# A change to a kernel

A Trainium2 kernel in raw Bass. Each change is traced through the code before it is run; then its result is given, and at the end why.

## The inputs

From the reference program:

~~~python
kernel_name = 'mk_xattn_ffn_d1_seqx_r8_1e18ba'
~~~

The reference program's inputs, by name, type and shape:

~~~text
x: float32 [4, 512, 128]
ctx_768: float32 [4, 77, 96]
L0_xattn_Wq: float32 [128, 128]
L0_xattn_bq: float32 [128]
L0_xattn_Wkv: float32 [256, 96]
L0_xattn_bkv: float32 [256]
L0_xattn_Wo: float32 [128, 128]
L0_xattn_bo: float32 [128]
L0_ffn_gate_w: float32 [8, 128]
L0_ffn_wg: float32 [8, 512, 128]
L0_ffn_wu: float32 [8, 512, 128]
L0_ffn_wd: float32 [8, 128, 512]
~~~

## The kernel

This version passes the check below. Parts that the changes do not touch are left out, as marked.

~~~python
from contextlib import ExitStack
import concourse.bass as bass
from concourse import mybir
ALU = mybir.AluOpType
ACT = mybir.ActivationFunctionType
F32 = mybir.dt.float32
F32R = mybir.dt.float32r
BF16 = mybir.dt.bfloat16
U32 = mybir.dt.uint32
X = mybir.AxisListType.X
P = 128
B, L, D = 4, 512, 128
LT = L // P
NT = B * LT
M, C = 77, 96
H, DH = 16, 8
G = 4
QD = H // G
E, I, TOPK = 8, 512, 2
IC = I // P
EPS = 1e-5
SCALE = float(DH) ** -0.5
ROW_HI, ROW_LO, ROW_KLO, ROW_MAX = 0, 8, 16, 24
SPAN = B * L + P
TILES = B * L * TOPK // P + E - 1
DUMMY = TILES - B * L * TOPK // P
ROWW = D + 2
RET = B * L * TOPK
LAST = TILES - 1
WARM = 24
def xattn_moe(nc, x, ctxT, wq, bq, wk, wv, wo, bo, gateT, wgu, wd, low, out):
    xg = nc.dram_tensor("xg", (E * SPAN + DUMMY * P, ROWW), F32, kind="Internal").ap()
    yr = nc.dram_tensor("yr", (RET + P, D), F32, kind="Internal").ap()
    with ExitStack() as ctx:
        def sb(name, shape, dt=F32):
            return ctx.enter_context(nc.sbuf_tensor(name, shape, dt))
        def sem(name):
            return ctx.enter_context(nc.semaphore(name))
        tok = sb("tok", [P, 3, B, LT, D])
        xa, xn, xb = tok[:, 0], tok[:, 1], tok[:, 2]
        ctxT_s = sb("ctxT_s", [C + 1, B * M])
        wq_s = sb("wq_s", [D, QD, P])
        bq_s = sb("bq_s", [P, QD])
        wk_s = sb("wk_s", [C + 1, QD, P])
        wv_s = sb("wv_s", [C + 1, D])
        wo_s = sb("wo_s", [D, D])
        bo_s = sb("bo_s", [P, D])
        gateT_s = sb("gateT_s", [D, E])
        wgu_s = sb("wgu_s", [D, E, 2 * I])
        wd_s = sb("wd_s", [P, E, IC * D])
        ident = sb("ident", [P, P])
        before = sb("before", [P, P], BF16)
        ones = sb("ones", [P, P], BF16)
        negpow = sb("negpow", [P, LT])
        low_rows = sb("low_rows", [P, 2])
        q_lo, k_lo = low_rows[:, 0:1], low_rows[:, 1:2]
        lane = sb("lane", [P, E])
        ret_row = sb("ret_row", [P, NT, TOPK])
        stat = sb("stat", [P, LT, 6])
        mv1 = sb("mv1", [P, B, LT, 2])
        ve1 = sb("ve1", [P, B, LT])
        rstd1 = sb("rstd1", [P, B, LT])
        xnT = sb("xnT", [D, 2, L])
        qt = sb("qt", [P, 2, L])
        qr = sb("qr", [P, 2, L], F32R)
        qs = sb("qs", [P, 2, QD, L], F32R)
        kr = sb("kr", [P, QD, B * M], F32R)
        ks = sb("ks", [P, QD, B, G, M], F32R)
        vp = sb("vp", [M, B, 2, 2, G, 32])
        nmx = sb("nmx", [P, 2, LT, G, QD])
        nmp = sb("nmp", [P, 2, LT, 2, G * QD], F32R)
        nmT = sb("nmT", [2 * H, 2, L], F32R)
        ER = 4
        ex = sb("ex", [M, ER, 2, L])
# ... lines 75 to 78 left out
        x2 = sb("x2", [P, B, LT, D])
        stat2 = sb("stat2", [P, LT, 6])
        mv2 = sb("mv2", [P, LT, 2])
        ve2 = sb("ve2", [P, LT])
        rstd2 = sb("rstd2", [P, LT])
        xs = sb("xs", [P, NT, TOPK, ROWW])
        yb = xs[:].rearrange("p t k w -> p (t k w)")[:, 0:NT * TOPK * D].rearrange("p (t k d) -> p t k d", k=TOPK, d=D)
        x2T = sb("x2T", [D, L])
        lg = sb("lg", [P, LT, E])
        top = sb("top", [P, LT, 8])
        topi = sb("topi", [P, LT, 8], U32)
        topf = sb("topf", [P, LT, TOPK])
        pick = sb("pick", [P, TOPK, LT, E])
# ... lines 92 to 112 left out
        blkf = sb("blkf", [1, TILES])
        tile_expert = sb("tile_expert", [1, TILES], U32)
        tile_block = sb("tile_block", [1, TILES], U32)
        pad_at = sb("pad_at", [1, E], U32)
        padrow = sb("padrow", [P, ROWW])
        warm = sb("warm", [P, 1])
        xt = tok[:, 0].rearrange("p b t d -> p (b t d)")[:, 0:2 * ROWW].rearrange("p (n w) -> p n w", n=2)
        eT = tok[:, 1, 0, 0:2]
        ysb = tok[:, 2, 0, 0:2]
        meta = sb("meta", [P, TILES, 2])
        sg, hid, hT = qt, osb, xnT
        ridx = sb("ridx", [P, 2], U32)
        work = [ctx.enter_context(nc.psum_tensor(f"work{n}", [P, 512], F32)) for n in range(3)]
        opv = ctx.enter_context(nc.psum_tensor("opv", [P, 512], F32))
        st = ctx.enter_context(nc.psum_tensor("st", [P, G, 512], F32))
        hT_bank = [opv, work[2]]
        s_x = [sem(f"s_xin{b}") for b in range(B)]
        s_wk = sem("s_wk"); s_wq = sem("s_wq"); s_wvo = sem("s_wvo"); s_moew = sem("s_moew")
        s_id = sem("s_id"); s_cst = sem("s_cst"); s_pool = sem("s_pool")
        s_dve = sem("s_dve")
        s_stat1 = sem("s_stat1"); s_rstd1 = sem("s_rstd1"); s_xn = sem("s_xn"); s_xb = sem("s_xb")
        s_kps = sem("s_kps"); s_kr = sem("s_kr"); s_ksr = sem("s_ksr"); s_kz = sem("s_kz")
        s_ks = sem("s_ks"); s_ks2 = sem("s_ks2")
        s_vps = sem("s_vps"); s_vp = sem("s_vp")
# ... lines 137 to 140 left out
        s_s = sem("s_s"); s_e = sem("s_e"); s_pv = sem("s_pv"); s_osb = sem("s_osb")
# ... lines 142 to 144 left out
        s_g = sem("s_g"); s_lg = sem("s_lg"); s_gap = sem("s_gap"); s_gexp = sem("s_gexp"); s_prob = sem("s_prob")
        s_chosen = sem("s_chosen"); s_rk = sem("s_rk"); s_pos = sem("s_pos"); s_row = sem("s_row")
        s_disp = sem("s_disp"); s_out = sem("s_out")
        s_warm = sem("s_warm"); s_pad = sem("s_pad"); s_padw = sem("s_padw"); s_tab = sem("s_tab")
        s_ld = [sem(f"s_ld{n}") for n in range(2)]
        s_meta = sem("s_meta")
        s_t = sem("s_t"); s_eT = sem("s_eT"); s_gate = sem("s_gate"); s_up = sem("s_up")
        s_silu = sem("s_silu"); s_hid = sem("s_hid"); s_h = sem("s_h"); s_hT = sem("s_hT")
        s_d = sem("s_d"); s_y = sem("s_y")
        s_ret = [sem(f"s_ret{n}") for n in range(2)]
        s_yb = [sem(f"s_yb{n}") for n in range(B)]
        s_fin = sem("s_fin")
        PAIRS, EARLY = H // 2, 3
        def to_scores(b):
            return ([("X", b)] + [("Q", b, i) for i in range(QD)] +
                    [("R", b, lt, i) for lt in range(LT) for i in range(QD)] + [("T", b)])
        def from_values(b):
            return [[("O", b, 0)], [("O", b, 1)], [("A", b)], [("W", b)], [], [("Y", b)], [("G", b)], [("K", b)]]
        steps = [("M", 0), ("KP", 0), ("N", 0), ("KP", 1), ("KB", 0), ("KP", 2), ("KB", 1), ("KP", 3), ("KB", 2)]
        first = to_scores(0)
        steps += first[:2] + [("KB", 3)] + first[2:9] + [("M", 1)] + first[9:13] + [("N", 1)] + first[13:] + [("VP", 0)]
        queue = []
        for n in range(B * PAIRS + 1):
# ... lines 168 to 176 left out
            if n:
                steps.append(("V", (n - 1) // PAIRS, (n - 1) % PAIRS))
            if n < 2 * PAIRS and n % PAIRS == 1:
                steps.append(("M", n // PAIRS + 2))
            if n < 2 * PAIRS and n % PAIRS == 3:
                steps.append(("N", n // PAIRS + 2))
            if b and n < B * PAIRS:
                steps += from_values(b - 1)[j]
        steps += sum(from_values(B - 1), [])
        reader = {"X": (s_xnT, lambda b: b + 1), "Q": (s_qt, lambda b, i: QD * b + i + 1),
                  "R": (s_mx, lambda b, lt, i: NT * b + QD * lt + i + 1), "T": (s_nm, lambda b: b + 1),
                  "O": (s_an, lambda b, h: 2 * b + h + 1), "A": (s_anT, lambda b: b + 1),
                  "W": (s_x2, lambda b: b + 1), "Y": (s_x2T, lambda b: b + 1),
                  "G": (s_lg, lambda b: b + 1), "K": (s_pos, lambda b: b + 1)}
        uses = [s for s in steps if s[0] in reader]
        turn = {s: n for n, s in enumerate(uses)}
        def claim(eng, s):
            n = turn[s]
            if n >= 3:
                who, value = reader[uses[n - 3][0]]
                eng.wait_ge(who, value(*uses[n - 3][1:]))
            return work[n % 3]
        FIRST, STOP = 4, LAST
        assert (STOP - FIRST) % 2 == 0
        def pipeline(eng, step):
            for t in range(-1, FIRST):
                step(t, t)
            with eng.Fori(0, (STOP - FIRST) // 2) as i:
                for c in range(2):
                    step(2 * i + FIRST + c, FIRST + c)
            for t in range(STOP, LAST + 3):
                step(t, t)
        def at_least(eng, s, value):
            if not isinstance(value, int) or value > 0:
                eng.wait_ge(s, value)
        block = ctx.enter_context(nc.Block())
        @block.sync
        def _(sp):
            def load_x(b):
                sp.dma_start(xa[:, b], x[b].rearrange("(t p) d -> p t d", p=P)).then_inc(s_x[b], 16)
            load_x(0)
            for dst, src in ((ctxT_s, ctxT), (wk_s, wk), (low_rows, low)):
                sp.dma_start(dst[:], src).then_inc(s_wk, 16)
            for dst, src in ((wq_s, wq), (bq_s, bq)):
                sp.dma_start(dst[:], src).then_inc(s_wq, 16)
            for b in range(1, B):
                load_x(b)
            for dst, src in ((wv_s, wv), (wo_s, wo), (bo_s, bo), (gateT_s, gateT)):
                sp.dma_start(dst[:], src).then_inc(s_wvo, 16)
            for e in range(E):
                sp.dma_start(wgu_s[:, e, :], wgu[e]).then_inc(s_moew, 16)
                sp.dma_start(wd_s[:, e, :], wd[e]).then_inc(s_moew, 16)
            sp.wait_ge(s_pad, 1)
            sp.dma_start(xg[E * SPAN:E * SPAN + P * DUMMY, :].rearrange("(n p) w -> p n w", p=P),
                         padrow[:, None, :].to_broadcast([P, DUMMY, ROWW])).then_inc(s_padw, 16)
            for b in range(B):
                sp.wait_ge(s_nm, b + 1)
                for n in range(2):
                    sp.dma_start(qs[ROW_MAX + n:P:32, b % 2, :, :].bitcast(F32),
                                 nmT[H * n:H * n + H, b % 2, :].bitcast(F32)).then_inc(s_nmd[b % 2], 16)
            sp.wait_ge(s_tab, 1)
            for e in range(0, E, 2):
                at = sp.value_load(pad_at[0:1, e:e + 1], min_val=e * SPAN, max_val=e * SPAN + B * L)
                sp.dma_start(xg[bass.ds(at, P), :], padrow[:]).then_inc(s_padw, 16)
            sp.wait_ge(s_padw, 16 * (E + 1))
            sp.wait_ge(s_disp, 16 * NT * TOPK)
            blocks = xg.rearrange("(n p) w -> n p w", p=P)
            def load(t, c):
                blk = sp.value_load(tile_block[0:1, bass.ds(t, 1)], min_val=0, max_val=E * SPAN // P + DUMMY - 1)
                at_least(sp, s_t, t - 1)
                at_least(sp, s_meta, t - 1)
                sp.dma_start(xt[:, c % 2, :],
                             blocks[bass.ds(blk, 1)].rearrange("a p w -> (a p) w")).then_inc(s_ld[c % 2], 16)
            load(0, 0)
            load(1, 1)
            with sp.Fori(1, (TILES - 1) // 2) as i:
                for c in range(2):
                    load(2 * i + c, 2 + c)
            load(LAST, LAST)
            for n in range(2):
                sp.wait_ge(s_ret[n], 16 * ((TILES + 1 - n) // 2))
            for b in range(B):
                sp.dma_start(yb[:, LT * b:LT * b + LT].rearrange("p t k d -> p t (k d)"),
                             yr[TOPK * L * b:TOPK * L * (b + 1), :].rearrange("(t p k) d -> p t (k d)", p=P, k=TOPK)).then_inc(s_yb[b], 16)
            for b in range(B):
                sp.wait_ge(s_fin, 2 * b + 2)
                sp.dma_start(out[b].rearrange("(t p) d -> p t d", p=P), x2[:, b]).then_inc(s_out, 16)
            sp.wait_ge(s_out, 16 * B)
        @block.gpsimd
        def _(pool):
# ... lines 267 to 274 left out
            def rstd_1(b):
                nonlocal done
                pool.wait_ge(s_stat1, b + 1)
                pool.tensor_scalar(ve1[:, b], mv1[:, b, :, 1], EPS, None, ALU.add).then_inc(s_pool, 1)
                done += 1
                pool.wait_ge(s_pool, done)
                pool.tensor_tensor(rstd1[:, b], ve1[:, b], negpow[:], ALU.pow).then_inc(s_rstd1, 1)
# ... lines 282 to 295 left out
            done += 1
            pool.wait_ge(s_pool, done)
            pool.iota(padrow[:, D + 1:D + 2], [[0, 1]], base=RET, channel_multiplier=1,
                      allow_small_or_imprecise_dtypes=True).then_inc(s_pad, 1)
            pool.iota(base[:], [[SPAN, E]], base=0, channel_multiplier=0,
                      allow_small_or_imprecise_dtypes=True).then_inc(s_cst, 1)
            pool.iota(steps128[:], [[P, NT]], base=0, channel_multiplier=0,
                      allow_small_or_imprecise_dtypes=True).then_inc(s_cst, 1)
            pool.iota(tile_no[:], [[1, TILES]], base=0, channel_multiplier=0,
                      allow_small_or_imprecise_dtypes=True).then_inc(s_cst, 1)
            pool.memset(one8[:], 1.0).then_inc(s_cst, 1)
            pool.wait_ge(s_wvo, 16 * 4)
            for b in range(B):
                if b >= 2:
                    rstd_1(b)
                pool.wait_ge(s_x[b], 16)
                pool.tensor_tensor(xb[:, b], xa[:, b], bo_s[:, None, :].to_broadcast([P, LT, D]), ALU.add).then_inc(s_xb, 1)
            for b in range(B):
                pool.wait_ge(s_stat2, b + 1)
                pool.tensor_scalar(ve2[:], mv2[:, :, 1], EPS, None, ALU.add).then_inc(s_pool, 1)
                done += 1
                pool.wait_ge(s_pool, done)
                if b:
                    pool.wait_ge(s_xs, b)
                pool.tensor_tensor(rstd2[:], ve2[:], negpow[:], ALU.pow).then_inc(s_rstd2, 1)
                pool.wait_ge(s_xs, b + 1)
                pool.tensor_copy(xs[:, LT * b:LT * b + LT, 1, 0:D], xs[:, LT * b:LT * b + LT, 0, 0:D]).then_inc(s_pool, 1)
                done += 1
                pool.wait_ge(s_pool, done)
                pool.wait_ge(s_prob, b + 1)
                pool.wait_ge(s_row, b + 1)
                for t in range(LT * b, LT * b + LT):
                    for k in range(TOPK):
                        pool.indirect_dma_start(out=xg, out_offset=bass.IndirectOffsetOnAxis(ap=row[:, t, k:k + 1], axis=0),
                                                in_=xs[:, t, k, :], in_offset=None).then_inc(s_disp, 16)
            last_row = pool.to_reg(RET - 1)
            def step(t, c):
                if c >= 2:
                    pool.wait_ge(s_y, t - 1)
                    pool.nop(nofuse=True)
                    pool.indirect_dma_start(out=yr, out_offset=bass.IndirectOffsetOnAxis(ap=ridx[:, c % 2:c % 2 + 1], axis=0),
                                            in_=ysb[:, c % 2, :], in_offset=None,
                                            bounds_check=last_row, oob_is_err=False).then_inc(s_ret[c % 2], 16)
            pipeline(pool, step)
        @block.tensor
        def _(pe):
# ... lines 342 to 344 left out
            for s in steps:
# ... lines 346 to 353 left out
                elif kind == "VP":
                    pe.wait_ge(s_wvo, 16 * 4)
                    for n in range(B):
                        last = nc.tensor.matmul(opv[0:M, D * n:D * n + D], ctxT_s[:, M * n:M * n + M], wv_s[:], start=True, stop=True)
                    last.then_inc(s_vps, 1)
                elif kind == "X":
                    pe.wait_ge(s_xn, b + 1)
                    for t in range(LT):
                        last = nc.tensor.transpose(w[:, P * t:P * t + P], xn[:, b, t, :], ident[:])
                    last.then_inc(s_xT, 1)
                elif kind == "Q":
                    i = s[2]
                    pe.wait_ge(s_xnT, b + 1)
                    pe.wait_ge(s_wq, 16 * 2)
                    nc.tensor.matmul(w[:], wq_s[:, i, :], xnT[:, b % 2, :], start=True, stop=True).then_inc(s_q, 1)
                elif kind == "R":
                    lt, i = s[2], s[3]
                    pe.wait_ge(s_qs, QD * b + i + 1)
                    if b == 0:
                        pe.wait_ge(s_ks, 2 * (i + 1))
                        pe.wait_ge(s_ks2, 2 * (i + 1))
                    nc.tensor.matmul(w[:, 0:G * M], qs[:, b % 2, i, P * lt:P * lt + P],
                                     ks[:, i, b].rearrange("p g m -> p (g m)"), start=True, stop=True).then_inc(s_l, 1)
                elif kind == "T":
                    pe.wait_ge(s_nmp, b + 1)
                    for t in range(LT):
                        last = nc.tensor.transpose(w[0:2 * H, P * t:P * t + P],
                                                   nmp[:, b % 2, t].bitcast(F32).rearrange("p a h -> p (a h)"), ident[:])
                    last.then_inc(s_nt, 1)
                elif kind == "S":
                    n = PAIRS * b + s[2]
                    i = s[2] // 2
                    pe.wait_ge(s_nmd[b % 2], 32 * (b // 2 + 1))
                    if n >= 2:
                        pe.wait_ge(s_e, n - 1)
                    for g in range(2 * (n % 2), 2 * (n % 2) + 2):
                        last = nc.tensor.matmul(st[0:M, g, :], ks[:, i, b, g, :], qs[:, b % 2, i, :], start=True, stop=True)
                    last.then_inc(s_s, 1)
                elif kind == "V":
                    n = PAIRS * b + s[2]
                    i = s[2] // 2
                    pe.wait_ge(s_vp, 1)
                    if s[2] % (PAIRS // 2) == 0 and n:
                        pe.wait_ge(s_osb, n // (PAIRS // 2))
                    pe.wait_ge(s_e, n + 1)
                    for g in range(2 * (n % 2), 2 * (n % 2) + 2):
                        last = nc.tensor.matmul(opv[32 * g:32 * g + 32, :], vp[:, b, i // 2, i % 2, g, :],
                                                ex[:, n % ER, g % 2, :], start=(i % 2 == 0), stop=(i % 2 == 1),
                                                tile_position=(0, 32 * g))
                    last.then_inc(s_pv, 1)
                elif kind == "O":
                    hf = s[2]
# ... lines 406 to 425 left out
                elif kind == "G":
                    pe.wait_ge(s_x2T, b + 1)
                    for t in range(LT):
                        last = nc.tensor.matmul(w[:, E * t:E * t + E], x2T[:, P * t:P * t + P], gateT_s[:], start=True, stop=True)
                    last.then_inc(s_g, 1)
                elif kind == "K":
                    pe.wait_ge(s_chosen, b + 1)
# ... lines 433 to 438 left out
                    for t in range(LT):
                        last = nc.tensor.matmul(w[:, LT * E:LT * E + E], ones[:], chosen[:, t, :],
                                                start=(t == 0), stop=(t == LT - 1))
                    last.then_inc(s_rk, 1)
            pe.wait_ge(s_e, PAIRS * B)
            pe.wait_ge(s_osb, 2 * B)
            pe.wait_ge(s_pos, B)
            pe.wait_ge(s_moew, 16 * 2 * E)
            pe.wait_ge(s_tab, 1)
            def step(t, c):
                if 0 <= c <= LAST:
                    e = pe.value_load(tile_expert[0:1, bass.ds(t, 1)], min_val=0, max_val=E - 1)
                    pe.wait_ge(s_eT, t + 1)
                    at_least(pe, s_silu, t - 1)
                    at_least(pe, s_hid, t - 1)
                    for n, done in ((0, s_gate), (1, s_up)):
                        nc.tensor.matmul(st[:, 2 * n + c % 2, :], eT[:, c % 2, :],
                                         wgu_s[:, bass.ds(e, 1), I * n:I * n + I].rearrange("p a n -> p (a n)"),
                                         start=True, stop=True).then_inc(done, 1)
                if c + 1 <= LAST:
                    pe.wait_ge(s_ld[(c + 1) % 2], 8 * (t + 1 - (c + 1) % 2) + 16)
                    at_least(pe, s_eT, t + 1)
                    nc.tensor.transpose(work[0][:, 0:P], xt[:, (c + 1) % 2, 0:D], ident[:]).then_inc(s_t, 1)
                if 1 <= c <= LAST + 1:
                    pe.wait_ge(s_hid, t)
                    at_least(pe, s_hT, t - 2)
                    for n in range(IC):
                        last = nc.tensor.transpose(hT_bank[(c + 1) % 2][:, P * n:P * n + P], hid[:, (c + 1) % 2, P * n:P * n + P], ident[:])
                    last.then_inc(s_h, 1)
                if c >= 2:
                    e = pe.value_load(tile_expert[0:1, bass.ds(t - 2, 1)], min_val=0, max_val=E - 1)
                    pe.wait_ge(s_hT, t - 1)
                    at_least(pe, s_y, t - 2)
                    for n in range(IC):
                        last = nc.tensor.matmul(work[1][:, 0:D], hT[:, c % 2, P * n:P * n + P],
                                                wd_s[:, bass.ds(e, 1), D * n:D * n + D].rearrange("p a n -> p (a n)"),
                                                start=(n == 0), stop=(n == IC - 1))
                    last.then_inc(s_d, 1)
            pipeline(pe, step)
        @block.scalar
        def _(act):
            for s in steps:
                kind = s[0]
                b = s[1]
                w = work[turn[s] % 3] if s in turn else None
                if kind == "KP":
                    i = s[1]
                    act.wait_ge(s_kps, i + 1)
                    nc.scalar.copy(kr[:, i, :], st[:, i, 0:B * M]).then_inc(s_kr, 1)
                elif kind == "KB":
                    i = s[1]
                    act.wait_ge(s_kz, i + 1)
                    act.wait_ge(s_ksr, i + 1)
                    for g in range(2, G):
                        r = slice(32 * g, 32 * g + 32)
                        nc.scalar.copy(ks[r, i, :, g, :], kr[r, i, :].bitcast(F32).rearrange("p (b m) -> p b m", b=B)).then_inc(s_ks2, 1)
                elif kind == "VP":
                    act.wait_ge(s_vps, 1)
                    act.wait_ge(s_cst, 2)
                    for hf in range(2):
                        for j in range(2):
                            last = nc.scalar.copy(vp[:, :, hf, j, :, 16 * j:16 * j + DH],
                                                  opv[0:M, :].rearrange("m (b q g d) -> m b q g d", b=B, q=QD, g=G)[:, :, 2 * hf + j])
                    last.then_inc(s_vp, 1)
                elif kind == "X":
                    act.wait_ge(s_xT, b + 1)
                    if b >= 2:
                        act.wait_ge(s_q, QD * (b - 1))
                    nc.scalar.copy(xnT[:, b % 2, :], w[:]).then_inc(s_xnT, 1)
                elif kind == "T":
                    act.wait_ge(s_nt, b + 1)
                    if b >= 2:
                        act.wait_ge(s_nmd[b % 2], 32 * (b // 2))
                    nc.scalar.copy(nmT[:, b % 2, :], w[0:2 * H, :]).then_inc(s_nm, 1)
                elif kind == "Q":
                    i = s[2]
# ... lines 515 to 548 left out
            for e in range(1, E, 2):
                at = act.value_load(pad_at[0:1, e:e + 1], min_val=e * SPAN, max_val=e * SPAN + B * L)
                act.dma_start(xg[bass.ds(at, P), :], padrow[:]).then_inc(s_padw, 16)
            def step(t, c):
                if 0 <= c <= LAST:
                    act.wait_ge(s_gate, t + 1)
                    at_least(act, s_hid, t - 1)
                    nc.scalar.activation(sg[:, c % 2, :], st[:, c % 2, :], ACT.Silu).then_inc(s_silu, 1)
                if c + 1 <= LAST:
                    act.wait_ge(s_t, t + 2)
                    at_least(act, s_up, t)
                    nc.scalar.copy(eT[:, (c + 1) % 2, :], work[0][:, 0:P]).then_inc(s_eT, 1)
                if 1 <= c <= LAST + 1:
                    act.wait_ge(s_h, t)
                    at_least(act, s_d, t - 2)
                    nc.scalar.copy(hT[:, (c + 1) % 2, :], hT_bank[(c + 1) % 2][:]).then_inc(s_hT, 1)
            pipeline(act, step)
        @block.vector
        def _(dve):
            chain = [0]
            def link(ins):
                chain[0] += 1
                ins.then_inc(s_dve, 1)
                dve.wait_ge(s_dve, chain[0])
            V = nc.vector
            def stats1(b):
                dve.wait_ge(s_x[b], 16)
                for t in range(LT):
                    ins = V.bn_stats(stat[:, t, :], xa[:, b, t, :])
                link(ins)
                for t in range(LT):
                    ins = V.bn_aggr(mv1[:, b, t, :], stat[:, t, :])
                ins.then_inc(s_stat1, 1)
            def norm1(b):
                dve.wait_ge(s_stat1, b + 1)
                dve.wait_ge(s_rstd1, b + 1)
                for t in range(LT):
                    ins = V.tensor_scalar(xn[:, b, t, :], xa[:, b, t, :], mv1[:, b, t, 0:1], rstd1[:, b, t:t + 1],
                                          ALU.subtract, ALU.mult)
                ins.then_inc(s_xn, 1)
            for i in range(QD):
                V.memset(ks[:, i].rearrange("p b c d -> p (b c d)").bitcast(F32), 0.0).then_inc(s_kz, 1)
            for s in steps:
                kind = s[0]
                b = s[1]
                w = work[turn[s] % 3] if s in turn else None
                if kind == "M":
                    stats1(b)
                elif kind == "N":
                    norm1(b)
                elif kind == "KP":
                    i = s[1]
                    dve.wait_ge(s_kr, i + 1)
                    dve.wait_ge(s_wk, 16 * 3)
                    V.scalar_tensor_tensor(kr[:, i, :], kr[:, i, :].bitcast(F32), k_lo, st[:, i, 0:B * M],
                                           ALU.mult, ALU.add).then_inc(s_ksr, 1)
                elif kind == "KB":
                    i = s[1]
                    dve.wait_ge(s_kz, i + 1)
                    dve.wait_ge(s_ksr, i + 1)
                    for g in range(2):
                        r = slice(32 * g, 32 * g + 32)
                        V.tensor_copy(ks[r, i, :, g, :], kr[r, i, :].bitcast(F32).rearrange("p (b m) -> p b m", b=B)).then_inc(s_ks, 1)
                elif kind == "Q":
                    n = QD * b + s[2]
                    dve.wait_ge(s_qt, n + 1)
                    if b >= 2:
                        dve.wait_ge(s_s, PAIRS * (b - 2) + 2 * s[2] + 2)
                    V.scalar_tensor_tensor(qs[:, b % 2, s[2], :], qr[:, n % 2, :].bitcast(F32), q_lo,
                                           qt[:, n % 2, :], ALU.mult, ALU.add).then_inc(s_qs, 1)
                elif kind == "R":
                    lt, i = s[2], s[3]
                    n = NT * b + QD * lt + i
                    dve.wait_ge(s_l, n + 1)
                    V.tensor_reduce(nmx[:, b % 2, lt, :, i], w[:, 0:G * M].rearrange("p (g m) -> p g m", g=G),
                                    X, ALU.max, negate=True).then_inc(s_mx, 1)
                elif kind == "T":
                    m = nmx[:, b % 2].rearrange("p t g i -> p t (g i)")
                    dve.wait_ge(s_mx, NT * (b + 1))
                    link(V.tensor_copy(nmp[:, b % 2, :, 0], m))
                    V.tensor_tensor(nmp[:, b % 2, :, 1], m, nmp[:, b % 2, :, 0].bitcast(F32), ALU.subtract).then_inc(s_nmp, 1)
                elif kind == "O":
                    hf = s[2]
# ... lines 632 to 708 left out
            V.tensor_scalar(tile_expert[:], expf[:], float(E - 1), None, ALU.min)
            V.tensor_tensor(tile_block[:], blkf[:], tile_no[:], ALU.add).then_inc(s_tab, 1)
            def step(t, c):
                if 0 <= c <= LAST:
                    dve.wait_ge(s_silu, t + 1)
                    dve.wait_ge(s_up, t + 1)
                    at_least(dve, s_h, t - 1)
                    V.tensor_tensor(hid[:, c % 2, :], st[:, 2 + c % 2, :], sg[:, c % 2, :], ALU.mult).then_inc(s_hid, 1)
                if c + 1 <= LAST:
                    dve.wait_ge(s_ld[(c + 1) % 2], 8 * (t + 1 - (c + 1) % 2) + 16)
                    V.tensor_copy(meta[:, bass.ds(t + 1, 1), :].rearrange("p a w -> p (a w)"), xt[:, (c + 1) % 2, D:D + 2]).then_inc(s_meta, 1)
                if c >= 2:
                    dve.wait_ge(s_d, t - 1)
                    at_least(dve, s_ret[c % 2], 8 * (t - 2 - c % 2))
                    dve.wait_ge(s_meta, t - 1)
                    V.tensor_copy(ridx[:, c % 2:c % 2 + 1], meta[:, bass.ds(t - 2, 1), 1])
                    V.tensor_scalar(ysb[:, c % 2, :], work[1][:, 0:D], meta[:, bass.ds(t - 2, 1), 0], None, ALU.mult).then_inc(s_y, 1)
            pipeline(dve, step)
            for b in range(B):
                dve.wait_ge(s_yb[b], 16)
                for k in range(TOPK):
                    V.tensor_tensor(x2[:, b], x2[:, b], yb[:, LT * b:LT * b + LT, k, :], ALU.add).then_inc(s_fin, 1)
                    dve.wait_ge(s_fin, 2 * b + k + 1)
def _layout(inputs):
    import numpy as np
    f = np.float32
# ... lines 735 to 767 left out
    wg, wu, wd = (np.asarray(inputs["L0_ffn_" + n]) for n in ("wg", "wu", "wd"))
    wgu = np.ascontiguousarray(np.concatenate([wg.transpose(0, 2, 1), wu.transpose(0, 2, 1)], axis=2))
    wdT = np.ascontiguousarray(wd.transpose(0, 2, 1).reshape(E, IC, P, D).transpose(0, 2, 1, 3).reshape(E, P, IC * D))
    return dict(x=x, ctxT=ctxT, wq=wq, bq=bqs, wk=wk, wv=wv, wo=wo, bo=bo, gateT=gateT, wgu=wgu, wd=wdT, low=low)
def kernel(**inputs):
    import concourse.bacc as _bacc
    from concourse.bass_utils import run_bass_kernel_spmd as _run
    nc = _bacc.Bacc("TRN2", target_bir_lowering=False, num_devices=1)
    arrays = _layout(inputs)
    args = {n: nc.dram_tensor(n + "_dram", a.shape, F32, kind="ExternalInput").ap() for n, a in arrays.items()}
    out = nc.dram_tensor("out_dram", (B, L, D), F32, kind="ExternalOutput").ap()
    xattn_moe(nc, out=out, **args)
    r = _run(nc, [{n + "_dram": a for n, a in arrays.items()}], core_ids=[0])
    return r.results[0]["out_dram"]
~~~

## The check

Each version is built for the chip and then run in the instruction-level simulator with its race detector on. The run must end, and the outputs must be finite and agree with the reference within bounds. A version can fail by a data race, a semaphore race, a deadlock, NaN or inf, wrong values, a read of memory that it has not written, or a refusal by the build. The simulator fills memory that was never written with NaN and refuses most reads of bytes that still belong to an earlier tile.

## Change 1, to the kernel above

~~~diff
--- before.py
+++ after.py
@@ -27,6 +27,7 @@
 ROWW = D + 2
 RET = B * L * TOPK
 LAST = TILES - 1
+STAGED = 5
 WARM = 24
 def xattn_moe(nc, x, ctxT, wq, bq, wk, wv, wo, bo, gateT, wgu, wd, low, out):
     xg = nc.dram_tensor("xg", (E * SPAN + DUMMY * P, ROWW), F32, kind="Internal").ap()
@@ -36,8 +37,7 @@
             return ctx.enter_context(nc.sbuf_tensor(name, shape, dt))
         def sem(name):
             return ctx.enter_context(nc.semaphore(name))
-        tok = sb("tok", [P, 3, B, LT, D])
-        xa, xn, xb = tok[:, 0], tok[:, 1], tok[:, 2]
+        xb = sb("xb", [P, B, LT, D])
         ctxT_s = sb("ctxT_s", [C + 1, B * M])
         wq_s = sb("wq_s", [D, QD, P])
         bq_s = sb("bq_s", [P, QD])
@@ -46,7 +46,11 @@
         wo_s = sb("wo_s", [D, D])
         bo_s = sb("bo_s", [P, D])
         gateT_s = sb("gateT_s", [D, E])
-        wgu_s = sb("wgu_s", [D, E, 2 * I])
+        wgu_s = sb("wgu_s", [D, STAGED, 2 * I])
+        split = sb("split", [P, E, 2, 2 * I], F32R)
+        whi, wlo = split[:, :, 0], split[:, :, 1]
+        split_words = split[:].rearrange("p e n w -> p (e n w)")
+        KS, KS_AT = QD * B * G * M, E * 2 * 2 * I - QD * B * G * M
         wd_s = sb("wd_s", [P, E, IC * D])
         ident = sb("ident", [P, P])
         before = sb("before", [P, P], BF16)
@@ -63,9 +67,10 @@
         xnT = sb("xnT", [D, 2, L])
         qt = sb("qt", [P, 2, L])
         qr = sb("qr", [P, 2, L], F32R)
-        qs = sb("qs", [P, 2, QD, L], F32R)
-        kr = sb("kr", [P, QD, B * M], F32R)
-        ks = sb("ks", [P, QD, B, G, M], F32R)
+        Q_AT = 4
+        qs = [split[:, Q_AT].rearrange("p n (i l) -> p (n i) l", l=L), sb("qs_odd", [P, QD, L], F32R)]
+        kr = split[:, 0, 0, 0:2 * B * M].rearrange("p (n m) -> p n m", n=2)
+        ks = split_words[:, KS_AT:KS_AT + KS].rearrange("p (i b g m) -> p i b g m", i=QD, b=B, g=G)
         vp = sb("vp", [M, B, 2, 2, G, 32])
         nmx = sb("nmx", [P, 2, LT, G, QD])
         nmp = sb("nmp", [P, 2, LT, 2, G * QD], F32R)
@@ -82,6 +87,7 @@
         ve2 = sb("ve2", [P, LT])
         rstd2 = sb("rstd2", [P, LT])
         xs = sb("xs", [P, NT, TOPK, ROWW])
+        xn = xs[:, :, 0, 0:D].rearrange("p (b t) d -> p b t d", b=B)
         yb = xs[:].rearrange("p t k w -> p (t k w)")[:, 0:NT * TOPK * D].rearrange("p (t k d) -> p t k d", k=TOPK, d=D)
         x2T = sb("x2T", [D, L])
         lg = sb("lg", [P, LT, E])
@@ -116,9 +122,9 @@
         pad_at = sb("pad_at", [1, E], U32)
         padrow = sb("padrow", [P, ROWW])
         warm = sb("warm", [P, 1])
-        xt = tok[:, 0].rearrange("p b t d -> p (b t d)")[:, 0:2 * ROWW].rearrange("p (n w) -> p n w", n=2)
-        eT = tok[:, 1, 0, 0:2]
-        ysb = tok[:, 2, 0, 0:2]
+        xt = xb[:, 0].rearrange("p t d -> p (t d)")[:, 0:2 * ROWW].rearrange("p (n w) -> p n w", n=2)
+        ysb = xb[:, 2, 0:2]
+        ehi, elo = qs[1][:, 0, 0:2 * P].rearrange("p (n m) -> p n m", n=2), qs[1][:, 1, 0:2 * P].rearrange("p (n m) -> p n m", n=2)
         meta = sb("meta", [P, TILES, 2])
         sg, hid, hT = qt, osb, xnT
         ridx = sb("ridx", [P, 2], U32)
@@ -127,7 +133,7 @@
         st = ctx.enter_context(nc.psum_tensor("st", [P, G, 512], F32))
         hT_bank = [opv, work[2]]
         s_x = [sem(f"s_xin{b}") for b in range(B)]
-        s_wk = sem("s_wk"); s_wq = sem("s_wq"); s_wvo = sem("s_wvo"); s_moew = sem("s_moew")
+        s_wk = sem("s_wk"); s_wq = sem("s_wq"); s_wvo = sem("s_wvo"); s_wgu = [sem(f"s_wgu{e}") for e in range(E)]; s_wd = sem("s_wd")
         s_id = sem("s_id"); s_cst = sem("s_cst"); s_pool = sem("s_pool")
         s_dve = sem("s_dve")
         s_stat1 = sem("s_stat1"); s_rstd1 = sem("s_rstd1"); s_xn = sem("s_xn"); s_xb = sem("s_xb")
@@ -148,13 +154,15 @@
         s_warm = sem("s_warm"); s_pad = sem("s_pad"); s_padw = sem("s_padw"); s_tab = sem("s_tab")
         s_ld = [sem(f"s_ld{n}") for n in range(2)]
         s_meta = sem("s_meta")
-        s_t = sem("s_t"); s_eT = sem("s_eT"); s_gate = sem("s_gate"); s_up = sem("s_up")
+        s_t = sem("s_t"); s_eT = sem("s_eT"); s_elo = sem("s_elo"); s_whi = sem("s_whi"); s_wlo = sem("s_wlo"); s_wlo2 = sem("s_wlo2"); s_gate = sem("s_gate"); s_up = sem("s_up")
         s_silu = sem("s_silu"); s_hid = sem("s_hid"); s_h = sem("s_h"); s_hT = sem("s_hT")
         s_d = sem("s_d"); s_y = sem("s_y")
         s_ret = [sem(f"s_ret{n}") for n in range(2)]
         s_yb = [sem(f"s_yb{n}") for n in range(B)]
         s_fin = sem("s_fin")
         PAIRS, EARLY = H // 2, 3
+        split_at = dict(zip((2, 4, 6, 12, B * PAIRS - 6), range(Q_AT + 1)))
+        ON_POOL = Q_AT
         def to_scores(b):
             return ([("X", b)] + [("Q", b, i) for i in range(QD)] +
                     [("R", b, lt, i) for lt in range(LT) for i in range(QD)] + [("T", b)])
@@ -180,9 +188,12 @@
                 steps.append(("M", n // PAIRS + 2))
             if n < 2 * PAIRS and n % PAIRS == 3:
                 steps.append(("N", n // PAIRS + 2))
+            if n in split_at:
+                steps.append(("E", split_at[n]))
             if b and n < B * PAIRS:
                 steps += from_values(b - 1)[j]
         steps += sum(from_values(B - 1), [])
+        steps += [("E", e) for e in range(Q_AT + 1, E)]
         reader = {"X": (s_xnT, lambda b: b + 1), "Q": (s_qt, lambda b, i: QD * b + i + 1),
                   "R": (s_mx, lambda b, lt, i: NT * b + QD * lt + i + 1), "T": (s_nm, lambda b: b + 1),
                   "O": (s_an, lambda b, h: 2 * b + h + 1), "A": (s_anT, lambda b: b + 1),
@@ -213,7 +224,7 @@
         @block.sync
         def _(sp):
             def load_x(b):
-                sp.dma_start(xa[:, b], x[b].rearrange("(t p) d -> p t d", p=P)).then_inc(s_x[b], 16)
+                sp.dma_start(xb[:, b], x[b].rearrange("(t p) d -> p t d", p=P)).then_inc(s_x[b], 16)
             load_x(0)
             for dst, src in ((ctxT_s, ctxT), (wk_s, wk), (low_rows, low)):
                 sp.dma_start(dst[:], src).then_inc(s_wk, 16)
@@ -223,17 +234,24 @@
                 load_x(b)
             for dst, src in ((wv_s, wv), (wo_s, wo), (bo_s, bo), (gateT_s, gateT)):
                 sp.dma_start(dst[:], src).then_inc(s_wvo, 16)
+            def load_wgu(e):
+                sp.dma_start(wgu_s[:, e % STAGED, :], wgu[e]).then_inc(s_wgu[e], 16)
+            for e in range(STAGED):
+                load_wgu(e)
             for e in range(E):
-                sp.dma_start(wgu_s[:, e, :], wgu[e]).then_inc(s_moew, 16)
-                sp.dma_start(wd_s[:, e, :], wd[e]).then_inc(s_moew, 16)
+                sp.dma_start(wd_s[:, e, :], wd[e]).then_inc(s_wd, 16)
             sp.wait_ge(s_pad, 1)
             sp.dma_start(xg[E * SPAN:E * SPAN + P * DUMMY, :].rearrange("(n p) w -> p n w", p=P),
                          padrow[:, None, :].to_broadcast([P, DUMMY, ROWW])).then_inc(s_padw, 16)
             for b in range(B):
                 sp.wait_ge(s_nm, b + 1)
                 for n in range(2):
-                    sp.dma_start(qs[ROW_MAX + n:P:32, b % 2, :, :].bitcast(F32),
+                    sp.dma_start(qs[b % 2][ROW_MAX + n:P:32, :, :].bitcast(F32),
                                  nmT[H * n:H * n + H, b % 2, :].bitcast(F32)).then_inc(s_nmd[b % 2], 16)
+                if b == 1:
+                    for e in range(STAGED, E):
+                        sp.wait_ge(s_wlo, e - STAGED + 1)
+                        load_wgu(e)
             sp.wait_ge(s_tab, 1)
             for e in range(0, E, 2):
                 at = sp.value_load(pad_at[0:1, e:e + 1], min_val=e * SPAN, max_val=e * SPAN + B * L)
@@ -308,9 +326,12 @@
             for b in range(B):
                 if b >= 2:
                     rstd_1(b)
-                pool.wait_ge(s_x[b], 16)
-                pool.tensor_tensor(xb[:, b], xa[:, b], bo_s[:, None, :].to_broadcast([P, LT, D]), ALU.add).then_inc(s_xb, 1)
+                pool.wait_ge(s_xn, b + 1)
+                pool.tensor_tensor(xb[:, b], xb[:, b], bo_s[:, None, :].to_broadcast([P, LT, D]), ALU.add).then_inc(s_xb, 1)
             for b in range(B):
+                for e in ((0, 1, 2), (3,), (), ())[b]:
+                    pool.wait_ge(s_whi, e + 1)
+                    pool.tensor_tensor(wlo[:, e], wgu_s[:, e], whi[:, e].bitcast(F32), ALU.subtract).then_inc(s_wlo, 1)
                 pool.wait_ge(s_stat2, b + 1)
                 pool.tensor_scalar(ve2[:], mv2[:, :, 1], EPS, None, ALU.add).then_inc(s_pool, 1)
                 done += 1
@@ -372,7 +393,7 @@
                     if b == 0:
                         pe.wait_ge(s_ks, 2 * (i + 1))
                         pe.wait_ge(s_ks2, 2 * (i + 1))
-                    nc.tensor.matmul(w[:, 0:G * M], qs[:, b % 2, i, P * lt:P * lt + P],
+                    nc.tensor.matmul(w[:, 0:G * M], qs[b % 2][:, i, P * lt:P * lt + P],
                                      ks[:, i, b].rearrange("p g m -> p (g m)"), start=True, stop=True).then_inc(s_l, 1)
                 elif kind == "T":
                     pe.wait_ge(s_nmp, b + 1)
@@ -387,7 +408,7 @@
                     if n >= 2:
                         pe.wait_ge(s_e, n - 1)
                     for g in range(2 * (n % 2), 2 * (n % 2) + 2):
-                        last = nc.tensor.matmul(st[0:M, g, :], ks[:, i, b, g, :], qs[:, b % 2, i, :], start=True, stop=True)
+                        last = nc.tensor.matmul(st[0:M, g, :], ks[:, i, b, g, :], qs[b % 2][:, i, :], start=True, stop=True)
                     last.then_inc(s_s, 1)
                 elif kind == "V":
                     n = PAIRS * b + s[2]
@@ -443,7 +464,9 @@
             pe.wait_ge(s_e, PAIRS * B)
             pe.wait_ge(s_osb, 2 * B)
             pe.wait_ge(s_pos, B)
-            pe.wait_ge(s_moew, 16 * 2 * E)
+            pe.wait_ge(s_wd, 16 * E)
+            pe.wait_ge(s_wlo, ON_POOL)
+            pe.wait_ge(s_wlo2, E - ON_POOL)
             pe.wait_ge(s_tab, 1)
             def step(t, c):
                 if 0 <= c <= LAST:
@@ -452,12 +475,15 @@
                     at_least(pe, s_silu, t - 1)
                     at_least(pe, s_hid, t - 1)
                     for n, done in ((0, s_gate), (1, s_up)):
-                        nc.tensor.matmul(st[:, 2 * n + c % 2, :], eT[:, c % 2, :],
-                                         wgu_s[:, bass.ds(e, 1), I * n:I * n + I].rearrange("p a n -> p (a n)"),
-                                         start=True, stop=True).then_inc(done, 1)
+                        whi_e, wlo_e = (w[:, bass.ds(e, 1), I * n:I * n + I].rearrange("p a n -> p (a n)") for w in (whi, wlo))
+                        nc.tensor.matmul(st[:, 2 * n + c % 2, :], ehi[:, c % 2, :], whi_e, start=True, stop=False)
+                        nc.tensor.matmul(st[:, 2 * n + c % 2, :], ehi[:, c % 2, :], wlo_e, start=False, stop=False)
+                        if n == 0:
+                            pe.wait_ge(s_elo, t + 1)
+                        nc.tensor.matmul(st[:, 2 * n + c % 2, :], elo[:, c % 2, :], whi_e, start=False, stop=True).then_inc(done, 1)
                 if c + 1 <= LAST:
                     pe.wait_ge(s_ld[(c + 1) % 2], 8 * (t + 1 - (c + 1) % 2) + 16)
-                    at_least(pe, s_eT, t + 1)
+                    at_least(pe, s_elo, t + 1)
                     nc.tensor.transpose(work[0][:, 0:P], xt[:, (c + 1) % 2, 0:D], ident[:]).then_inc(s_t, 1)
                 if 1 <= c <= LAST + 1:
                     pe.wait_ge(s_hid, t)
@@ -484,14 +510,16 @@
                 if kind == "KP":
                     i = s[1]
                     act.wait_ge(s_kps, i + 1)
-                    nc.scalar.copy(kr[:, i, :], st[:, i, 0:B * M]).then_inc(s_kr, 1)
+                    if i >= 2:
+                        act.wait_ge(s_ks, 2 * (i - 1))
+                    nc.scalar.copy(kr[:, i % 2, :], st[:, i, 0:B * M]).then_inc(s_kr, 1)
                 elif kind == "KB":
                     i = s[1]
                     act.wait_ge(s_kz, i + 1)
                     act.wait_ge(s_ksr, i + 1)
                     for g in range(2, G):
                         r = slice(32 * g, 32 * g + 32)
-                        nc.scalar.copy(ks[r, i, :, g, :], kr[r, i, :].bitcast(F32).rearrange("p (b m) -> p b m", b=B)).then_inc(s_ks2, 1)
+                        nc.scalar.copy(ks[r, i, :, g, :], kr[r, i % 2, :].bitcast(F32).rearrange("p (b m) -> p b m", b=B)).then_inc(s_ks2, 1)
                 elif kind == "VP":
                     act.wait_ge(s_vps, 1)
                     act.wait_ge(s_cst, 2)
@@ -500,6 +528,15 @@
                             last = nc.scalar.copy(vp[:, :, hf, j, :, 16 * j:16 * j + DH],
                                                   opv[0:M, :].rearrange("m (b q g d) -> m b q g d", b=B, q=QD, g=G)[:, :, 2 * hf + j])
                     last.then_inc(s_vp, 1)
+                elif kind == "E":
+                    act.wait_ge(s_wgu[b], 16)
+                    if b == 0:
+                        act.wait_ge(s_ks, 2 * QD)
+                    elif b == Q_AT:
+                        act.wait_ge(s_s, PAIRS * (B - 1))
+                    elif b > Q_AT:
+                        act.wait_ge(s_s, PAIRS * B)
+                    nc.scalar.copy(whi[:, b], wgu_s[:, b % STAGED]).then_inc(s_whi, 1)
                 elif kind == "X":
                     act.wait_ge(s_xT, b + 1)
                     if b >= 2:
@@ -557,7 +594,7 @@
                 if c + 1 <= LAST:
                     act.wait_ge(s_t, t + 2)
                     at_least(act, s_up, t)
-                    nc.scalar.copy(eT[:, (c + 1) % 2, :], work[0][:, 0:P]).then_inc(s_eT, 1)
+                    nc.scalar.copy(ehi[:, (c + 1) % 2, :], work[0][:, 0:P]).then_inc(s_eT, 1)
                 if 1 <= c <= LAST + 1:
                     act.wait_ge(s_h, t)
                     at_least(act, s_d, t - 2)
@@ -574,7 +611,7 @@
             def stats1(b):
                 dve.wait_ge(s_x[b], 16)
                 for t in range(LT):
-                    ins = V.bn_stats(stat[:, t, :], xa[:, b, t, :])
+                    ins = V.bn_stats(stat[:, t, :], xb[:, b, t, :])
                 link(ins)
                 for t in range(LT):
                     ins = V.bn_aggr(mv1[:, b, t, :], stat[:, t, :])
@@ -583,11 +620,11 @@
                 dve.wait_ge(s_stat1, b + 1)
                 dve.wait_ge(s_rstd1, b + 1)
                 for t in range(LT):
-                    ins = V.tensor_scalar(xn[:, b, t, :], xa[:, b, t, :], mv1[:, b, t, 0:1], rstd1[:, b, t:t + 1],
+                    ins = V.tensor_scalar(xn[:, b, t, :], xb[:, b, t, :], mv1[:, b, t, 0:1], rstd1[:, b, t:t + 1],
                                           ALU.subtract, ALU.mult)
                 ins.then_inc(s_xn, 1)
             for i in range(QD):
-                V.memset(ks[:, i].rearrange("p b c d -> p (b c d)").bitcast(F32), 0.0).then_inc(s_kz, 1)
+                V.memset(ks[:, i].rearrange("p b g m -> p (b g m)").bitcast(F32), 0.0).then_inc(s_kz, 1)
             for s in steps:
                 kind = s[0]
                 b = s[1]
@@ -596,11 +633,14 @@
                     stats1(b)
                 elif kind == "N":
                     norm1(b)
+                elif kind == "E" and b >= ON_POOL:
+                    dve.wait_ge(s_whi, b + 1)
+                    V.tensor_tensor(wlo[:, b], wgu_s[:, b % STAGED], whi[:, b].bitcast(F32), ALU.subtract).then_inc(s_wlo2, 1)
                 elif kind == "KP":
                     i = s[1]
                     dve.wait_ge(s_kr, i + 1)
                     dve.wait_ge(s_wk, 16 * 3)
-                    V.scalar_tensor_tensor(kr[:, i, :], kr[:, i, :].bitcast(F32), k_lo, st[:, i, 0:B * M],
+                    V.scalar_tensor_tensor(kr[:, i % 2, :], kr[:, i % 2, :].bitcast(F32), k_lo, st[:, i, 0:B * M],
                                            ALU.mult, ALU.add).then_inc(s_ksr, 1)
                 elif kind == "KB":
                     i = s[1]
@@ -608,13 +648,13 @@
                     dve.wait_ge(s_ksr, i + 1)
                     for g in range(2):
                         r = slice(32 * g, 32 * g + 32)
-                        V.tensor_copy(ks[r, i, :, g, :], kr[r, i, :].bitcast(F32).rearrange("p (b m) -> p b m", b=B)).then_inc(s_ks, 1)
+                        V.tensor_copy(ks[r, i, :, g, :], kr[r, i % 2, :].bitcast(F32).rearrange("p (b m) -> p b m", b=B)).then_inc(s_ks, 1)
                 elif kind == "Q":
                     n = QD * b + s[2]
                     dve.wait_ge(s_qt, n + 1)
                     if b >= 2:
                         dve.wait_ge(s_s, PAIRS * (b - 2) + 2 * s[2] + 2)
-                    V.scalar_tensor_tensor(qs[:, b % 2, s[2], :], qr[:, n % 2, :].bitcast(F32), q_lo,
+                    V.scalar_tensor_tensor(qs[b % 2][:, s[2], :], qr[:, n % 2, :].bitcast(F32), q_lo,
                                            qt[:, n % 2, :], ALU.mult, ALU.add).then_inc(s_qs, 1)
                 elif kind == "R":
                     lt, i = s[2], s[3]
@@ -717,6 +757,9 @@
                 if c + 1 <= LAST:
                     dve.wait_ge(s_ld[(c + 1) % 2], 8 * (t + 1 - (c + 1) % 2) + 16)
                     V.tensor_copy(meta[:, bass.ds(t + 1, 1), :].rearrange("p a w -> p (a w)"), xt[:, (c + 1) % 2, D:D + 2]).then_inc(s_meta, 1)
+                    dve.wait_ge(s_eT, t + 2)
+                    at_least(dve, s_up, t)
+                    V.tensor_tensor(elo[:, (c + 1) % 2, :], work[0][:, 0:P], ehi[:, (c + 1) % 2, :].bitcast(F32), ALU.subtract).then_inc(s_elo, 1)
                 if c >= 2:
                     dve.wait_ge(s_d, t - 1)
                     at_least(dve, s_ret[c % 2], 8 * (t - 2 - c % 2))
~~~

### Trace

1. Hunks in order.
- `STAGED = 5`; `tok` goes, and `xb` becomes its own [P,4,4,128] buffer.
- `wgu_s` shrinks to 5 slots. `split` [P,8,2,1024] F32R holds `whi` and `wlo`.
- `qs[0]`, `kr` (now 2 slots) and `ks` become windows of `split`; `qs_odd` is new.
- `xn` becomes a window of `xs`. `xt` and `ysb` move into `xb`. `ehi` and `elo` live in `qs_odd`.
- `s_moew` is replaced by `s_wgu[e]` and `s_wd`. `s_elo`, `s_whi`, `s_wlo` and `s_wlo2` are new.
- "E" steps are added at n = 2, 4, 6, 12, 26 and at the end.
- SP loads x into `xb`, stages experts 0..4, then loads 5..7 after b == 1.
- Pool adds the bias in place after `s_xn` and makes `wlo` 0..3. DVE makes `wlo` 4..7.
- PE uses three F32R matmuls per gate/up half. ACT writes `ehi`, DVE writes `elo`.

2. Layout of `split` in words per partition. Expert e holds 2048e to 2048e+2047, the first 1024 `whi`, the rest `wlo`. `kr` is words 0..615, inside `whi[0]`. `qs[0]` is expert 4, 8192..10239; "p n (i l)" with l=512 gives 2*2=4 rows of 512, matching QD. `KS` = 4*4*4*77 = 4928, so `KS_AT` = 16384-4928 = 11456: `ks` covers the end of `wlo[5]` and all of experts 6 and 7. Experts 1..3 overlap no live window.

3. Space. `split` adds 65536 bytes. Savings are 16384 (`tok`), 12288 (`wgu_s`), 8192 (half of `qs`), 4928 (`kr`) and 19712 (`ks`), 61504 in all. Growth is 4032 bytes. The printed buffers of the old version come to roughly 194 KB; several allocations are in omitted lines, so the total cannot be formed. A residual build risk stays.

4. Does two-slot `kr` lose data? The order is KP0, KP1, KB0, KP2, KB1, KP3, KB2, KB3. ACT KP2 overwrites slot 0 after `act.wait_ge(s_ks, 2)`, which is both DVE copies of KB0. ACT's own KB0 copies precede it in a strict FIFO queue. KP3 waits for 4, which is KB1. DVE KP2 waits `s_kr` 3, so its in-place write follows ACT's reads. For a cycle, ACT KP2 needs DVE KB0, which needs only `s_ksr` 1 and `s_kz`; DVE KP1 before it needs ACT KP1, already issued. No cycle.

5. E(0) at n=2 writes `whi[0]` over `kr`. `act.wait_ge(s_ks, 2 * QD)` is 8, all DVE reads; ACT's KB3 reads are earlier in its queue. Data comes from `s_wgu[0]`, whose load SP issues before it blocks on `s_pad`.

6. E(4) at n=26 overwrites `qs[0]`, used by batches 0 and 2. `s_s` >= 24 means S indices 0..23, so all of batch 2. The batch 2 R matmuls precede S(2) on PE, and MATMULs complete in order. The nmd DMA for b=2 was waited for by those S steps. Batch 3 uses `qs_odd`. DVE's `wlo[4]` write follows `s_whi` 5. Closed.

7. E(5..7) overwrite `ks`. The wait `s_s` >= 32 covers all S and, by PE order, all R. `wlo[5]` reaches `ks` words 11456.., but it waits for `s_whi` 6, itself after that wait.

8. Slot reuse in `wgu_s`: experts 5, 6, 7 go to slots 0, 1, 2. SP waits for `s_wlo` 1, 2, 3; Pool made those after `s_whi` 1, 2, 3, so both ACT's and Pool's reads are over. ACT then waits for `s_wgu[5..7]`. Slots 3 and 4 are not reloaded. Each load has its own semaphore; `s_wd` is waited only at its full 128.

9. Can SP's new wait deadlock? SP stands after nmd(1) until `s_wlo` 3. Pool first needs `s_xn` 4, which is N(3) at n=11, and `s_whi` 3 at n=6. N(3) needs `s_rstd1` 4; Pool gives it after `s_xn` 3 (N(2), n=3) and `s_stat1` 4 (M(3), n=9). S(2,0) is index 16, so its need for nmd(2) comes later than n=11; the lines placing S are omitted. W(0) at n=11 comes after N(3) in the list, and of the `s_xn` counts `s_xb` 1 needs only 1. Pool at b=1 waits for `s_whi` 4, E(3) at n=12, before the W(1) statistics at n=19. The earlier rstd_1 calls for b=0 and 1 are in omitted lines, as `if b >= 2` implies. No cycle.

10. In-place `xb`: DVE's bn_stats and norm1 read x from `xb`, norm1's last op gives `s_xn`, and Pool adds the bias after `s_xn` b+1. The removed `s_x[b]` wait is implied, since DVE waited for it before stats1. The W reader, in omitted lines, still gets x + bo.

11. `xn` in `xs`: norm1(b) writes columns 0..127 of k=0, rows of batch b only. Are they still read when `xs(b)` is overwritten? X(b) on PE precedes R(b), DVE's R waits `s_l`, and Y(b) comes later. N(3) at n=11 touches no row of batch 0. Columns D and D+1 lie outside the window. The copy to k=1 and the scatter are unchanged.

12. `xt` takes words 0..259 of `xb[:,0]`, `ysb` batch 2's first rows. SP's first tile load waits for all `s_disp`, which follow `s_xs` 4 and hence every W read. `ysb` is written by DVE after its own W reads. The two ranges do not meet.

13. MoE steady state. At t=-1, PE transposes tile 0; ACT waits `s_t` 1 and writes `ehi[0]`; DVE waits `s_eT` 1 and writes `elo[0]`. The two readers of the `work[0]` bank are thus ordered. At t=0 PE waits `s_eT` 1, runs two matmuls, waits `s_elo` 1 and finishes the group. Its next transpose waits `s_elo` 1, so `work[0]` is free of both. At t=4, writing slot 1 for tile 5 waits `s_up` 4: tiles 0..3 finished, tile 3 being slot 1's last reader. At t=37 the last pair is made for tile 38; t=38 makes none. The old `s_silu` and `s_hid` waits protect the st banks.

14. Does the new DVE wait close a cycle? DVE in step t needs ACT's `ehi` for t+1, which needs PE's transpose t+1 and `s_up` t. PE gets there needing `s_elo` t+1, made in DVE step t-1. PE's down matmul needs `s_y` t-2, also made in DVE step t-1. Each dependence points backwards.

15. Are `ehi`/`elo` free of `qs_odd` readers? ACT passed `s_s` 32 in E(5) before any step, and DVE writes `elo` after `s_eT`.

16. Legality. `elo` has one PSUM input and one SBUF input. Pool's `wlo` touches SBUF only. All six matmul operands are F32R with 512 columns in one bank; `ds(e,1)` has count 1, so "p a n -> p (a n)" merges. The first matmul has start=True, the middle neither, the third stop=True. Pool writing F32R is new; the Trainium skill does not say it is barred.

17. Values: hi*hi + hi*lo + lo*hi drops only lo*lo, a tiny term. Routing is computed before this and does not change. The final PE waits are 4 for `s_wlo` (Pool makes 3+1) and 4 for `s_wlo2` (DVE makes 4..7).

18. No fault was found. The riskiest new access is ACT's `whi[4]` over live `qs[0]`, closed by `act.wait_ge(s_s, PAIRS * (B - 1))`; next is SP's wait on `s_wlo`, closed by N(3) standing before S(2,0). What remains is the unseen space total and Pool's F32R output. The forecast is a pass.

Verdict before the run: it passes the check (chance of passing: 83 in 100).

### Result

The version failed with a data race.

~~~text
RaceCondition: Single-core race (core 0)
WRITE(split) without proper synchronization with prior op READ(split) which is Activation instruction #3, but this WRITE is only synchronized with Activation instructions through #2.
Prior Instruction I-2006 : ACT TensorCopy wait:S[s_ksr]>=1 out=[dt.float32r@split_set+1060186:[[16384, 32], [308, 4], [1, 77]]] in=[dt.float32@split_set+1048576:[[16384, 32], [1, 308]]]  update:S[s_ks2]++1
Current Instruction I-2010 : ACT TensorCopy wait:S[s_ks]>=2 out=[dt.float32r@split_set:[[16384, 128], [1, 308]]] in=[dt.float32@st_set+1024:[[2048, 128], [1, 308]]]  update:S[s_kr]++1
~~~

## Trying a fix

The current instruction, I-2010, is ACT's KP2 copy: it writes `split` words 0..307, `kr` slot 0, after `s_ks` reaches 2. The prior one, I-2006, is ACT's KB0 copy for g = 2: it starts at partition 64, reads the same slot and increments `s_ks2`. ACT issues KP0, KP1, then KB0's two copies, so that read is ACT instruction #3. `s_ks` counts only DVE's copies; the facts carried with it reach ACT only through #2. Folding `kr` to `i % 2` set this off, and step 4 wrongly let queue order stand for completion. KP i needs `s_ks2` at 2 * (i - 1), which covers both ACT copies of KB(i-2). E(0) overwrites `kr` with the same one-sided wait; it needs `s_ks2` at 8 for KB2 and KB3.

~~~diff
--- before.py
+++ after.py
@@ -513,4 +513,5 @@
                     if i >= 2:
                         act.wait_ge(s_ks, 2 * (i - 1))
+                        act.wait_ge(s_ks2, 2 * (i - 1))
                     nc.scalar.copy(kr[:, i % 2, :], st[:, i, 0:B * M]).then_inc(s_kr, 1)
                 elif kind == "KB":
@@ -533,4 +534,5 @@
                     if b == 0:
                         act.wait_ge(s_ks, 2 * QD)
+                        act.wait_ge(s_ks2, 2 * QD)
                     elif b == Q_AT:
                         act.wait_ge(s_s, PAIRS * (B - 1))
~~~

Before KP2 and KP3, `s_ks2` must reach 2 and 4, counts that KB0 and KB1 supply earlier on ACT. Before E(0) it must reach 8, after all four KB steps. No wait needs a later ACT instruction, so no cycle or count problem appears, and no space is added. DVE's in-place write inherits the order through `s_kr`. The remaining risk is a second fault in the large change, especially an alias touched by left-out lines. Chance of passing: 82 in 100.

The patched version passed the check.

The run confirms that the two waits together pass the check; the patched version was not run on a chip. The KP wait cures the fault with a real completion edge and gives up any overlap of KP2 or KP3 with the ACT reads of the slot. No run tested the E(0) hunk alone, so it is not proven; printed waits through PE and DVE likely order those reads already, so the statement above that E(0) needs its own wait on `s_ks2` is not borne out. The change is otherwise kept whole.

## Why change 1 failed

The deciding rule comes from the message: ACT's program order does not order a write after its own earlier read; a wait or an explicit drain must. The wait on DVE's count carries ACT's completion only as far as DVE itself had waited for it, which is `s_kr` 2.

In the passing kernel each `i` had its own `kr` slot, which nothing wrote again after KB read it.

Harm on a chip is unclear: the Trainium skill gives ScalarE a strict FIFO queue with overlapping ACTIVATEs and a same-engine read-after-write hazard, while this is a write after a read.

The trace in hindsight. Step 4 reached the exact pair and closed it with "ACT's own KB0 copies precede it in a strict FIFO queue". The Trainium skill states FIFO for the queue, but also says back-to-back ACTIVATEs overlap by about 93 ns, and reports a same-engine read-after-write as unsafe without a semaphore. The clause "DVE KP2 waits `s_kr` 3, so its in-place write follows ACT's reads" concerns another write than the reported one: `s_kr` 3 marks the completion of KP2's own copy. In the patched version that copy itself waits for those reads, so the clause's conclusion holds.

Step 5 used the same argument, "ACT's KB3 reads are earlier in its queue". Its conclusion likely holds for another reason: PE's R steps wait for `s_ks2` up to 8, then `s_l`, `s_mx`, `s_nmp` and `s_nt` carry that to ACT's T(0), which stands before E(0). Step 5 never traced this chain.

The sums in step 3 (61504 saved, 4032 grown) recount correctly. Step 18 ranked `whi[4]` as riskiest and passed over the two-slot `kr`.

To carry over. When a buffer is cut to fewer slots, check that each overwriting instruction is ordered after the completion of every earlier compute read of its slot, by its own wait or an explicit drain, or through a chain of waits. This includes reads on its own engine's queue, and a wait on one reader's semaphore covers another reader on a different engine only as far as the first had itself waited for it.
